# A change to a kernel

A Trainium2 kernel in raw Bass. Each change is traced through the code before it is run; then its result is given, and at the end why.

## The inputs

From the reference program:

~~~python
kernel_name = 'mk_flamingo_gated_d4_seqx_r8_8a6472'
~~~

The reference program's inputs, by name, type and shape:

~~~text
x: float32 [4, 512, 128]
ctx_1024: float32 [4, 77, 128]
mask_BxSxS2_bk0: bool [4, 512, 77]
mask_Bx1x1xS2_bf1: bool [4, 1, 1, 77]
g_xattn: float32 [4]
g_ffn: float32 [4]
L0_xattn_Wq: float32 [128, 128]
L0_xattn_bq: float32 [128]
L0_xattn_Wk: float32 [128, 128]
L0_xattn_bk: float32 [128]
L0_xattn_Wv: float32 [128, 128]
L0_xattn_bv: float32 [128]
L0_xattn_Wo: float32 [128, 128]
L0_xattn_bo: float32 [128]
L0_ffn_router_w: float32 [128, 8]
L0_ffn_router_b: float32 [8]
L0_ffn_expert_w: float32 [8, 128, 128]
L0_ffn_expert_b: float32 [8, 128]
L1_xattn_Wq: float32 [128, 128]
L1_xattn_Wk: float32 [128, 128]
L1_xattn_Wv: float32 [128, 128]
L1_xattn_gq: float32 [128]
L1_xattn_bq: float32 [128]
L1_xattn_gk: float32 [128]
L1_xattn_bk: float32 [128]
L1_xattn_gv: float32 [128]
L1_xattn_bv: float32 [128]
L1_ffn_gate_w: float32 [8, 128]
L1_ffn_wg: float32 [8, 512, 128]
L1_ffn_bg: float32 [8, 512]
L1_ffn_wi: float32 [8, 512, 128]
L1_ffn_bi: float32 [8, 512]
L1_ffn_wo: float32 [8, 128, 512]
L1_ffn_bo: float32 [8, 128]
L2_xattn_Wq: float32 [128, 1024]
L2_xattn_bq: float32 [1024]
L2_xattn_Wk: float32 [128, 1024]
L2_xattn_bk: float32 [1024]
L2_xattn_Wv: float32 [128, 1024]
L2_xattn_bv: float32 [1024]
L2_xattn_Wo: float32 [1024, 128]
L2_xattn_bo: float32 [128]
L2_ffn_g1: float32 [128]
L2_ffn_Wq: float32 [128, 128]
L2_ffn_Wdkv: float32 [128, 64]
L2_ffn_Wuk: float32 [64, 128]
L2_ffn_Wuv: float32 [64, 128]
L2_ffn_Wo: float32 [128, 128]
L2_ffn_g2: float32 [128]
L2_ffn_gate_w: float32 [128, 8]
L2_ffn_w1: float32 [8, 128, 256]
L2_ffn_w2: float32 [8, 256, 128]
L3_xattn_w_q: float32 [128, 128]
L3_xattn_b_q: float32 [128]
L3_xattn_w_k: float32 [128, 128]
L3_xattn_b_k: float32 [128]
L3_xattn_w_v: float32 [128, 128]
L3_xattn_b_v: float32 [128]
L3_xattn_w_o: float32 [128, 128]
L3_xattn_b_o: float32 [128]
L3_ffn_Wp1: float32 [128, 128]
L3_ffn_bp1: float32 [128]
L3_ffn_Wp2: float32 [128, 8]
L3_ffn_bp2: float32 [8]
L3_ffn_W1: float32 [8, 128, 256]
L3_ffn_b1: float32 [8, 256]
L3_ffn_W2: float32 [8, 256, 128]
L3_ffn_b2: float32 [8, 128]
L3_ffn_Wo: float32 [128, 128]
L3_ffn_bo: float32 [128]
~~~

## The kernel

This version passes the check below. Parts that the changes do not touch are left out, as marked.

~~~python
import numpy as np
import concourse.bass as bass
from concourse import mybir
from contextlib import ExitStack
F32 = mybir.dt.float32
BF16 = mybir.dt.bfloat16
F16 = mybir.dt.float16
I32 = mybir.dt.int32
U8 = mybir.dt.uint8
ALU = mybir.AluOpType
ACT = mybir.ActivationFunctionType
AX = mybir.AxisListType
B, S, D = 4, 512, 128
KEYS = 77
H, HD = 16, 8
HD2 = 64
P = 128
TB = S // P
NT = B * TB
HK = H * KEYS
CK = B * KEYS
NC = -(-HK // P)
# ... lines 23 to 35 left out
LN_EPS, RMS_EPS = 1e-5, 1e-6
X0, F0, X1, F1, X2, MLA, MOE, X3, F3 = range(9)
KV1 = 2
ROUNDS = {X0: 1, F0: 1, X1: 2, F1: 1, X2: 1, MLA: 2, MOE: 1, X3: 1, F3: 1}
TURNED = {X0: 1, F0: 1, X1: 2, F1: 1, X2: 1, MLA: 1, MOE: 1, X3: 1, F3: 1}
def before(table, s, kv):
    return sum(B * table[i] for i in range(s)) + (kv if s > X1 else 0)
ROUND0 = {s: before(ROUNDS, s, KV1) + (KV1 if s == X1 else 0) for s in range(9)}
TURN0 = {s: before(TURNED, s, KV1) + (KV1 if s == X1 else 0) for s in range(9)}
X_NEW = {X0: NT, F0: B + NT, X1: NT, F1: B + NT * E, X2: NT, MLA: B, MOE: NT * E, X3: B + NT, F3: B}
XNEW0 = {s: 2 + sum(X_NEW[i] for i in range(s)) for s in range(10)}
LAYER = {X0: 0, X1: 1, X2: 2, X3: 3}
# ... lines 48 to 54 stand in the diff
class Tile:
    def __init__(self, g, u, k):
        self.k = k
        self.n = k if g is None else g * u + k
        self.group = k // TB if g is None else (g + k // TB if u == TB else None)
    def slot(self, m):
        return self.k % m
def skewed_loop(eng, steps, total, unroll):
# ... lines 63 to 84 left out
GROUPS = {
    "a": [("ident", P), ("hm", H), ("desc", E), ("gates", 8), ("ctxT", CK),
# ... lines 87 to 104 left out
def build(nc, x_in, packed, w_ffn1, w_moe, w_ffn3, rope, mask1, mask3, out):
    ctx = ExitStack()
    with ctx:
        def sb(name, shape, dt=F32):
            return ctx.enter_context(nc.sbuf_tensor(name, shape, dt))
        def sem(name):
            return ctx.enter_context(nc.semaphore(name))
        W = sb("W", [P, PACKED])
        def w(name, rows=P):
            a, n = PLACE[name]
            return W[0:rows, a:a + n]
        x = sb("x", [P, NT, D])
        FT = sb("FT", [P, B * S])
        xn_s = sb("xn_s", [P, TB, D])
        xnT_s = sb("xnT_s", [P, S])
        q1_s = sb("q1_s", [P, S])
        oT_s = (q1_s, xnT_s)
        qs = sb("qs", [P, 2, P])
        KBD = sb("KBD", [P, B, HK])
        VW = sb("VW", [P, B, NC, D])
        VBD = sb("VBD", [P, HK])
        att = sb("att", [P, 4, HK])
        PT = sb("PT", [P, 2, NC, P])
        C = sb("C", [P, B * HK])
        U = sb("U", [P, 3 * E * HID1])
        mask_u8 = sb("mask_u8", [P, NT * KEYS], U8)
        mask3_u8 = sb("mask3_u8", [P, CK], U8)
        bo3 = sb("bo3", [P, D])
        identb = sb("identb", [P, P], BF16)
        cmaskb = sb("cmaskb", [P, HK], BF16)
        diagb = sb("diagb", [P, P], BF16)
        tg = sb("tg", [P, 8])
        stats = sb("stats", [P, NT, 6])
        mv = sb("mv", [P, NT, 2])
# ... lines 139 to 144 stand in the diff
        ri = sb("ri", [P, 2, H])
        negm = sb("negm", [P, 2, TB])
        rec = sb("rec", [P, TB])
        o_sum = sb("o_sum", [P, TB, VE])
        w_all = sb("w_all", [P, NT, E])
        w_c = sb("w_c", [P, TB, E])
        G3 = sb("G3", [P, 6, B, E])
        hp_s = sb("hp_s", [P, B])
        chosen = sb("chosen", [P, B], I32)
        r_s = PT[:, 0, 0:TB, :]
        att_flat = att[:, :, :].rearrange("p a n -> p (a n)")
        wT_s = att_flat[0:E, 2 * HK:2 * HK + B * S].rearrange("e (i p) -> e i p", p=P)
        wT_c = PT[0:E, 0, 0:TB, :]
        G = att[:, :, :].rearrange("p a n -> p (a n)")[:, 0:12 * NT * E].rearrange("p (k t e) -> p k t e", k=12, e=E)
        xn_at = (xn_s, PT[:, 1, 4:8, :])
        VBD_at = (VBD[:, :], att[:, 3, :])
        mask3_f = att[:, 1, 0:CK]
        kT_s = att[:, 0, 0:CK]
        vT_s = PT[:, 0, 0:4, :].rearrange("p c n -> p (c n)")[:, 0:CK]
# ... lines 164 to 168 left out
        y = U[:, 9100:9100 + NT * D].rearrange("p (t d) -> p t d", d=D)
        cosT = U[:, 11264:11264 + S]
        sinT = U[:, 11264 + S:11264 + 2 * S]
        WG1 = U[:, 0:E * HID1].rearrange("p (e n) -> p e n", e=E)
        WI1 = U[:, E * HID1:2 * E * HID1].rearrange("p (e n) -> p e n", e=E)
        WO1 = U[:, 2 * E * HID1:3 * E * HID1].rearrange("p (e j d) -> p e j d", e=E, d=D)
        bgi = sb("bgi", [P, 2, E, J1])
        W1M = U[:, 0:E * HID2].rearrange("p (e n) -> p e n", e=E)
        W2M = U[:, E * HID2:2 * E * HID2].rearrange("p (e j d) -> p e j d", e=E, d=D)
        W3F = U[:, 4096:4096 + E * SEL].rearrange("p (e n) -> p e n", e=E)
        mneg = C[:, 0:NT * KEYS].rearrange("p (t k) -> p t k", k=KEYS)
# ... lines 180 to 186 stand in the diff
        nb3 = C[:, 0:B * HK // 2].bitcast(BF16).rearrange("p (b n) -> p b n", b=B)
        qh = VBD[:, 0:2 * S].rearrange("p (a n) -> p a n", a=2)
        Pm = att[:, :, :].rearrange("p a n -> p (a n)")[:, 0:2 * TB * S].rearrange("p (a i n) -> p a i n", a=2, i=TB)
        o_s = C[:, B * S:2 * B * S].rearrange("p (t d) -> p t d", d=D)
        c_s = C[:, B * S:2 * B * S]
        R0 = 12 * NT * E
        sg = att_flat[:, R0:R0 + 2 * S].rearrange("p (a n) -> p a n", a=2)
        hh = att_flat[:, R0 + 2 * S:R0 + 4 * S].rearrange("p (a n) -> p a n", a=2)
        sel = att[:, 0:2, 0:SEL]
        hh3 = att_flat[:, 2 * HK:2 * HK + 2 * J2 * S].rearrange("p (a f n) -> p a f n", a=2, f=J2)
        wide = PT[:, :, 0:E, :]
        hsum = PT[:, :, E, :]
        ps = ctx.enter_context(nc.psum_tensor("ps", [P, 8, BANK], F32))
# ... lines 200 to 204 left out
        s_stats, s_aggr, s_ve, s_rstd, s_xn = map(sem, ("stats_done", "aggregated", "var_eps", "rstd_done", "normed"))
# ... lines 206 to 212 left out
        y_set, nb_set, mneg_set, scratch = sem("y_set"), sem("nb_set"), sem("mneg_set"), sem("scratch")
# ... lines 214 to 219 left out
        m_scores, m_rowmax, m_expd, m_probsT_ps, m_probsT, m_attn, m_rec, m_normed = map(
            sem, ("m_scores", "m_rowmax", "m_expd", "m_probsT_ps", "m_probsT", "m_attn", "m_rec", "m_normed"))
# ... lines 222 to 224 left out
        v_chain, v_split = sem("v_chain"), sem("v_split")
# ... lines 226 to 235 left out
        def tiles_before(s):
            return LAYER[s] * NT
# ... lines 238 to 243 left out
        def turn_bank(s, b):
            return 5 if s in (X0, F0, F1, MOE) and b % 2 == 1 else 7
        def tok(b, i, n=1):
            return bass.ds(b * TB + i, n)
        def cols(b, n=S):
# ... lines 249 to 268 left out
        def _(sp):
            for sm, n in CREDITS:
                sp.sem_inc(sm, n)
            def load(dst, src, g):
                sp.dma_start(dst, src).then_inc(ld[g], 16)
# ... lines 274 to 287 left out
            load(U[:, 11264:11264 + 2 * S], rope, "rope")
            sp.wait_ge(x_new, XNEW0[MLA])
            load(U[:, 4096:4096 + E * SEL], w_ffn3, "f3")
            for b in range(B):
                sp.wait_ge(x_new, XNEW0[F3] + b + 1)
                sp.dma_start(out[b * S:(b + 1) * S, :].rearrange("(t p) d -> p t d", p=P),
# ... lines 294 to 296 left out
        def _(pe):
            mm = pe.matmul
            ident = w("ident")
# ... lines 300 to 304 left out
            def turn(nth, rounds, rows=P, s=None, b=0):
                pe.wait_ge(s_xn, TB * rounds)
                two = s is not None and turn_bank(s, 1) != 7
                pe.wait_ge(turned_sb, nth if two else nth + 1)
                bank = 7 if s is None else turn_bank(s, b)
                for i in range(TB):
                    t = pe.transpose(ps[:, bank, i * rows:(i + 1) * rows], xn_at[nth % 2][0:rows, i, :],
                                     ident[0:rows, 0:rows])
                t.then_inc(turned, 1)
            def prepare(s, after):
                starts(pe, s)
                first = B if s == MLA else 0
                ahead = 1 if turn_bank(s, 1) != 7 else 0
                if s in WARM:
                    pe.wait_ge(turned_sb, TURN0[s] + 1)
                    keep_warm(WARM[s])
                for b in range(B + ahead):
                    if b < B:
                        if b == 0 and ahead:
                            pe.wait_ge(turned_sb, TURN0[s] + 1)
                        turn(TURN0[s] + b, ROUND0[s] + first + b + 1, s=s, b=b)
                    if after is not None and b >= ahead:
                        after(b - ahead)
            def turned_copied(s, b):
                pe.wait_ge(turned_sb, TURN0[s] + b + 2)
# ... lines 330 to 335 left out
            def weighted_bias(n, rows):
                pe.wait_ge(w_ready, n + 1)
                for b in range(B):
                    for i in range(TB):
                        t = pe.transpose(ps[0:E, 2 + b, i * P:(i + 1) * P], w_all[:, b * TB + i, :], ident)
                    t.then_inc(wT_ps, 1)
                for b in range(B):
                    pe.wait_ge(wT_sb, n * B + b + 1)
                    for i in range(TB):
                        t = mm(ps[:, 2 + b, i * D:(i + 1) * D], wT_s[:, b * TB + i, :], rows, start=True, stop=True)
                    t.then_inc(wb_ps, 1)
            def fold_values(s, wo, b):
                n = FOLD[s] * B + b
                pe.wait_ge(vbd, n + 1)
                pe.wait_ge(vw_sb, n + 1)
                for c in range(NC):
                    m = P if c < NC - 1 else LAST
                    t = mm(ps[0:m, fold_bank(s, b) + c // 4, (c % 4) * D:(c % 4 + 1) * D], VBD_at[b % 2][:, c * P:c * P + m], wo,
                           start=True, stop=True)
                t.then_inc(vw_ps, 1)
            def keys_values(s):
                starts(pe, s)
                if s in (X0, X3):
# ... lines 359 to 364 left out
                        mm(ps[:, 2, 0:CK], w("rot"), kT_s, start=True, stop=True).then_inc(kv_ps, 1)
                        pe.wait_ge(kv_chain, 3)
                    fold_values(s, w(f"{l}wo"), 0)
                elif s == X1:
                    for b in range(B):
                        t = mm(ps[0:KEYS, b // 2, (b % 2) * 2 * D:(b % 2 + 1) * 2 * D],
                               w("ctxT")[:, b * KEYS:(b + 1) * KEYS], w("1wkv"), start=True, stop=True)
# ... lines 372 to 378 stand in the diff
                        if u >= 6:
                            pe.wait_ge(kv_sb, KV_SB0[X2] + u - 5)
                        wt = w("2wk") if u % 2 == 0 else w("2wv")
                        c = u // 2
                        mm(ps[:, u % 6, 0:CK], wt[:, c * D:(c + 1) * D], w("ctxT"), start=True, stop=True)\
                            .then_inc(kv_ps, 1)
                    keep_warm(WARM_FOLD)
                    pe.wait_ge(kv_sb, KV_SB0[X2] + H)
                    for u in range(3 * H):
# ... lines 388 to 391 left out
                        rows = slice(r, r + HD2)
                        lhs = (w("2wqT")[rows, c * D:(c + 1) * D],
                               w("2b")[rows, c:c + 1].to_broadcast([HD2, P]),
                               w("2wo")[rows, c * D:(c + 1) * D])[k]
                        rhs = (kT2, kT2, vT2)[k][rows, c, :]
# ... lines 397 to 399 left out
                    for b in range(B):
                        if b >= 2:
                            pe.wait_ge(fold_act, 3 * H // 2 + b - 1)
                        for c in range(NC):
                            m = P if c < NC - 1 else LAST
                            k = 3 * (b % 2) + c // 4
                            t = pe.transpose(ps[0:m, k, (c % 4) * D:(c % 4 + 1) * D], VWT[:, b, c * P:c * P + m],
                                             ident)
                        t.then_inc(fold_ps, 1)
            def cross(s):
                n0 = tiles_before(s)
                def score(t):
                    pe.wait_ge(staged, t.n + n0 + 1)
                    if s in (X1, X2):
                        pe.wait_ge(scores_read, t.n + (LAYER[s] - 1) * NT + 1)
                    else:
                        pe.wait_ge(shifted, t.n + n0 + 1)
# ... lines 417 to 426 left out
                def turn_probs(t):
                    pe.wait_ge(probs, t.n + n0 + 3)
                    if isinstance(t.n, int) and t.n == 0 and s in (X0, X3):
                        pe.wait_ge(vw_sb, (FOLD[s] + 1) * B + 1)
                    for k in range(3):
                        pe.wait_ge(probsT, t.n * 3 + 3 * n0 + k + 1)
                        for c in range(4 * k, min(4 * k + 4, NC)):
                            m = P if c < NC - 1 else LAST
                            q = pe.transpose(ps[0:m, 3 + k, (c % 4) * P:(c % 4 + 1) * P],
                                             att[:, 2 + t.slot(2), c * P:c * P + m], ident)
# ... lines 437 to 439 left out
                def late_fold(t):
                    if s in (X0, X3) and isinstance(t.n, int) and t.n + 2 < B:
                        fold_values(s, w(f"{LAYER[s]}wo"), t.n + 2)
                def product(t):
                    pe.wait_ge(x_new, t.n + XNEW0[s] + (B if s == X3 else 0) - 1)
                    for k in range(3):
                        pe.wait_ge(probsT, t.n * 3 + 3 * n0 + k + 4)
                        for c in range(4 * k, min(4 * k + 4, NC)):
                            m = P if c < NC - 1 else LAST
                            q = mm(ps[:, 6 + t.slot(2), 0:D], PT[0:m, t.slot(2), c, :],
# ... lines 450 to 463 left out
                skewed_loop(pe, [(score, 0), (late_fold, 0), (product, 3), (turn_probs, 2)], NT, TB)
            def experts(s, J, wg, wi, wo):
                units = E * J
                u0 = UNIT0[s]
                bias = 1 if s == F1 else 0
# ... lines 469 to 471 left out
                def chunk(c):
                    def up(u):
                        e, j = divmod(u, J)
                        if s == F1:
# ... lines 476 to 479 left out
                        if wi is not None:
# ... lines 481 to 483 left out
                    def down(u):
                        e, j = divmod(u, J)
                        if s == F1:
# ... lines 487 to 496 left out
                    for u in range(1, units):
                        up(u)
                        if s == F1 and u == 1:
                            pe.wait_ge(scratch_w, c + 1)
                            for i in range(TB):
                                t = pe.transpose(ps[0:E, 6, i * P:(i + 1) * P], w_c[:, i, :], ident)
                            t.then_inc(wT_ps, 1)
                        down(u - 1)
                        if s == F1 and u == 2:
# ... lines 506 to 517 left out
            fold_values(X0, w("0wo"), 1)
# ... lines 519 to 526 left out
                    m = mm(ps[:, 6 * t.slot(2) + c, :], qs[:, t.slot(2), :], w("0we")[:, c * BANK:(c + 1) * BANK],
                           start=True, stop=True)
                m.then_inc(e0_ps, 1)
            skewed_loop(pe, [(experts0, 0)], NT, TB)
            keys_values(X1)
            def q1(b):
                turned_copied(X1, b)
                for i in range(TB):
# ... lines 535 to 541 stand in the diff
            cross(X1)
            prepare(F1, lambda b: route(F1, b, w("1gw")))
            pe.wait_ge(ld["f1"], 16)
            experts(F1, J1, WG1, WI1, WO1)
            keys_values(X2)
            prepare(X2, None)
            cross(X2)
            pe.wait_ge(ld["d"], 16)
            def latents(b):
                turned_copied(MLA, b)
                mm(ps[:, 6, :], w("mwq"), xnT_s[:, :], start=True, stop=True).then_inc(mla_ps, 1)
                mm(ps[0:LAT, 5, :], w("mwd"), xnT_s[:, :], start=True, stop=True).then_inc(mla_ps, 1)
            prepare(MLA, latents)
            for b in range(B):
                pe.wait_ge(mla_sb, b * 2 + 2)
                for i in range(TB):
                    t = mm(ps[:, b, i * D:(i + 1) * D], c_s[0:LAT, b * S + i * P:b * S + (i + 1) * P], w("mwuv", LAT),
                           start=True, stop=True)
                t.then_inc(v_ps, 1)
                pe.wait_ge(mla_sb, 2 * B)
                if b >= 2:
                    pe.wait_ge(mla_sb, 2 * B + b - 1)
# ... lines 564 to 570 stand in the diff
                n = t.n
                b, _ = batch_and_head(t)
                pe.wait_ge(head_q, n + 1)
                for i in range(TB):
                    pe.wait_ge(m_expd, n * 4 + i + 1)
                    z = (i + 1) * P
                    mm(ps[:, i, i * P:z], identb[:, :], diagb[:, :], start=True, stop=False, skip_group_check=True)
                    mm(ps[:, i, 0:z], qh[:, t.slot(2), i * P:(i + 1) * P], KT[:, bass.ds(b * S, z)], start=False, stop=True,
                       skip_group_check=True).then_inc(m_scores, 1)
            def turn_probs(t):
                n = t.n
                for k in range(3):
                    pe.wait_ge(m_probsT, n * 3 + k + 1)
                    for c in range(4 * k, min(4 * k + 4, len(BLOCKS))):
# ... lines 585 to 587 left out
                        q = pe.transpose(ps[:, 4 + k, (c % 4) * P:(c % 4 + 1) * P],
                                         Pm[:, t.slot(2), i, j * P:(j + 1) * P], ident)
# ... lines 590 to 603 left out
            for b in range(B):
                for i in range(TB):
                    t = pe.transpose(ps[:, b, i * P:(i + 1) * P], o_s[:, b * TB + i, :], ident)
# ... lines 607 to 613 left out
            prepare(MOE, lambda b: route(MOE, b, w("mgw")))
            pe.wait_ge(ld["moe"], 16)
            experts(MOE, J2, W1M, None, W2M)
            keys_values(X3)
            def q3(b):
# ... lines 619 to 623 left out
                mm(ps[:, 3 + b % 3, :], w("rot"), FT[:, b * S:(b + 1) * S], start=True, stop=True).then_inc(rot_ps, 1)
            prepare(X3, q3)
            fold_values(X3, w("3wo"), 1)
            cross(X3)
            prepare(F3, None)
            pe.wait_ge(turned_sb, TURN0[F3] + B + 1)
            mm(ps[:, 6, 0:B], w("wp1"), FT[:, S - 1:B * S:S], start=True, stop=True).then_inc(pol, 1)
# ... lines 631 to 641 left out
            def down3(t):
# ... lines 643 to 649 left out
                pe.wait_ge(x_new, t.n + XNEW0[F3])
# ... lines 651 to 655 left out
        def _(act):
# ... lines 657 to 659 left out
            def turned_copy(s, b, k, copies):
                act.wait_ge(turned, TURN0[s] + k * B + b + 2)
                for dst, scale, bias in copies:
                    if bias is not None:
                        t = go(dst, ps[:, turn_bank(s, b), :], ACT.Identity, scale=scale, bias=bias)
                    elif scale is not None:
                        t = go(dst, ps[:, turn_bank(s, b), :], ACT.Copy, scale=scale)
                    else:
                        t = go(dst, ps[:, turn_bank(s, b), :], ACT.Copy)
# ... lines 669 to 675 left out
            def fold_values(s, b):
                n = b + FOLD[s] * B
                act.wait_ge(vw_ps, n + 3)
                copy_vw(b, fold_bank(s, b)).then_inc(vw_sb, 1)
            def keys_values(s):
                starts(act, s)
                if s in (X0, X3):
# ... lines 683 to 685 left out
                    go(kT_s, ps[:, 0, 0:CK], ACT.Identity, bias=b_[:, 1:2]).then_inc(kv_sb, 1)
                    act.wait_ge(kv_ps, KV_PS0[s] + 2)
                    go(vT_s, ps[:, 1, 0:CK], ACT.Identity, bias=b_[:, 2:3]).then_inc(kv_sb, 1)
                    fold_values(s, 0)
                elif s == X1:
                    act.wait_ge(ld["b"], 16)
                    gb = w("1gb")
                    for r, dst in enumerate((kT_s, vT_s)):
# ... lines 694 to 700 stand in the diff
                        c = u // 2
                        act.wait_ge(kv_ps, KV_PS0[X2] + u + 1)
                        k = 8 if u % 2 == 0 else 16
                        go((kT2 if u % 2 == 0 else vT2)[:, c, :], ps[:, u % 6, 0:CK], ACT.Identity,
                           bias=w("2b")[:, k + c:k + c + 1]).then_inc(kv_sb, 1)
                    for u in range(0, 3 * H, 2):
                        act.wait_ge(fold_ps, u + 1)
                        go(folded(u), ps[:, u % 6, 0:CK].rearrange("p (b k) -> p b k", k=KEYS), ACT.Copy)\
# ... lines 709 to 712 left out
            def cross(s, scale):
                n0 = tiles_before(s)
                def stage(t):
                    act.wait_ge(scores, t.n + n0 + 1)
                    go(qs[:, t.slot(2), :], FT[:, bass.ds(t.n * P, P)], ACT.Copy).then_inc(staged, 1)
                def exponent(t):
                    act.wait_ge(shifted, t.n + n0 + 2)
                    act.wait_ge(probsT_ps, t.n * 3 + 3 * n0 + 3)
                    go(att[:, 2 + t.slot(2), :], att[:, t.slot(2), :], ACT.Exp, scale=scale).then_inc(expd, 1)
                def evacuate(t):
                    act.wait_ge(attn_out, t.n + n0 + 1)
                    for k in range(3):
                        act.wait_ge(probsT_ps, t.n * 3 + 3 * n0 + k + 7)
                        if k < 2:
                            go(PT[:, t.slot(2), 4 * k:4 * k + 4, :].rearrange("p c n -> p (c n)"), ps[:, 3 + k, :],
                               ACT.Copy).then_inc(probsT, 1)
                        else:
                            go(PT[:, t.slot(2), 8, :], ps[:, 5, 0:P], ACT.Copy)
                            go(PT[0:LAST, t.slot(2), 9, :], ps[0:LAST, 5, P:2 * P], ACT.Copy).then_inc(probsT, 1)
                def late_fold(t):
                    if s in (X0, X3) and isinstance(t.n, int) and t.n + 2 < B:
                        fold_values(s, t.n + 2)
                skewed_loop(act, [(stage, 0), (evacuate, 3), (exponent, 1), (late_fold, 0)], NT, TB)
            def gate_exp(n, chain, src, dst):
                act.wait_ge(gate_chain, chain)
                go(dst, src, ACT.Exp).then_inc(exp_gate, 1)
# ... lines 739 to 743 left out
            def hidden(s, J, dst):
                units = E * J
                u0 = UNIT0[s]
                with act.Fori(0, B) as c:
                    for u in range(units):
                        e, j = divmod(u, J)
                        if s == F1 and u == 2:
# ... lines 751 to 753 left out
                        if s == F1:
                            act.wait_ge(gated, c * units + u0 + u + 1)
                            go(dst[:, u % 2, :], ps[:, u % 2, :], ACT.Silu, bias=bgi[:, 0, e, j:j + 1]).then_inc(silu, 1)
                        else:
                            act.wait_ge(down_ps, c * units + u0 + u + 1)
                            go(dst[:, u % 2, :], ps[:, u % 2, :], ACT.Silu).then_inc(silu, 1)
# ... lines 760 to 764 left out
            fold_values(X0, 1)
# ... lines 766 to 770 left out
            gate_exp(0, 3, G[:, 1, :, :], G[:, 2, :, :])
            copy_wT(0)
            def stage0(t):
                act.wait_ge(e0_ps, t.n + 1)
                go(qs[:, t.slot(2), :], FT[:, bass.ds(t.n * P, P)], ACT.Copy).then_inc(e0_staged, 1)
            act.wait_ge(turned_sb, TURN0[F0] + B + 1)
            skewed_loop(act, [(stage0, 0)], NT, TB)
# ... lines 778 to 784 stand in the diff
            act.wait_ge(turned_sb, TURN0[X1] + 2 * B + 1)
            cross(X1, 1.0)
            starts(act, F1)
            for b in range(B):
                turned_copy(F1, b, 0, [(FT[:, cols(b)], None, None)])
            gate_exp(1, TOP1 + 12, G[:, 10, :, 0:1], G[:, 11, :, 0:1])
            act.wait_ge(ld["bgi"], 16)
            hidden(F1, J1, sg)
# ... lines 793 to 795 left out
            act.wait_ge(turned_sb, TURN0[X2] + B + 1)
            cross(X2, HD2 ** -0.5)
            starts(act, MLA)
            act.wait_ge(ld["d"], 16)
            for b in range(B):
                turned_copy(MLA, b, 0, [(xnT_s[:, :], w("mg")[:, 0:1], None)])
# ... lines 802 to 836 left out
            starts(act, MOE)
            for b in range(B):
                turned_copy(MOE, b, 0, [(FT[:, cols(b)], w("mg")[:, 1:2], None)])
            gate_exp(2, TOP1 + TOP2 + 12, G[:, 10, :, 0:1], G[:, 11, :, 0:1])
            hidden(MOE, J2, hh)
# ... lines 842 to 846 left out
            fold_values(X3, 1)
            act.wait_ge(roped, B)
            cross(X3, HD ** -0.5)
            starts(act, F3)
            for b in range(B):
                turned_copy(F3, b, 0, [(FT[:, cols(b)], None, None)])
# ... lines 853 to 862 left out
                act.wait_ge(r3_ps, t.n + 1)
                wait(act, o3_ps, t.n)
                go(r_s[:, :, :].rearrange("p i d -> p (i d)"), ps[:, 2, :], ACT.Identity,
                   bias=sel[:, t.slot(2), SEL - 1:SEL]).then_inc(r3_sb, 1)
            skewed_loop(act, [(gelu3, 0), (result3, 1)], B, 2)
        @block.gpsimd
        def _(pool):
# ... lines 870 to 879 stand in the diff
            def block_values(s, b):
                pool.wait_ge(vw_ps, b + FOLD[s] * B + 1)
                tt(heads(VBD_at[b % 2]), vT_s[:, b * KEYS:(b + 1) * KEYS].unsqueeze(1).to_broadcast([P, H, KEYS]),
                   over_keys(w("hm")), ALU.mult).then_inc(vbd, 1)
            def values_and_roots(s):
                starts(pool, s)
                if s == X1:
                    for r in range(KV1):
                        root(ROUND0[X1] - KV1 + r, r)
# ... lines 889 to 897 stand in the diff
                def normalize(t):
                    pool.wait_ge(recip, t.n + n0 + 1)
                    p = heads(att[:, 2 + t.slot(2), :])
                    tt(p, p, over_keys(ri[:, t.slot(2), :]), ALU.mult).then_inc(probs, 1)
                skewed_loop(pool, [(normalize, 0)], NT, TB)
            pool.wait_ge(ld["a"], 16)
            values_and_roots(X0)
            cross(X0)
            pool.wait_ge(ld["m1"], 16)
            pool.tensor_scalar(C[:, 0:NT * KEYS], mask_u8[:, :], 1.0e9, -1.0e9, ALU.mult, ALU.add).then_inc(mneg_set, 1)
            roots(F0)
            values_and_roots(X1)
            roots(X1, 1)
            cross(X1)
            roots(F1)
# ... lines 913 to 924 stand in the diff
                tt(qh[:, t.slot(2), :], FT[:, cols(b)], w("hm")[:, bass.ds(h, 1)].to_broadcast([P, S]), ALU.mult)\
                    .then_inc(head_q, 1)
            skewed_loop(pool, [(head_queries, 0)], B * H, 2)
            starts(pool, MOE)
            roots(MOE)
            pool.wait_ge(ld["m3"], 16)
            for b in range(B):
                t = pool.tensor_scalar(heads(nb3[:, b, :]),
                                       mask3_u8[:, b * KEYS:(b + 1) * KEYS].unsqueeze(1).to_broadcast([P, H, KEYS]),
                                       -NEG, NEG, ALU.mult, ALU.add)
            t.then_inc(nb_set, 1)
            values_and_roots(X3)
            cross(X3)
            roots(F3)
        @block.vector
        def _(dve):
# ... lines 941 to 952 stand in the diff
                    tt(msq[0:rows, at], mean, mean, ALU.mult).then_inc(scratch, 1)
                    dve.wait_ge(scratch, rms)
# ... lines 955 to 968 stand in the diff
            def xn_of(nth, rows=P):
                return lambda i: xn_at[nth % 2][0:rows, i, :]
            def rows_of(t, b):
                return lambda i: t[:, b * TB + i, :]
            def norm_x(s):
                for b in range(B):
# ... lines 975 to 985 stand in the diff
                starts(dve, s)
                dst = KBD[:, :, :].rearrange("p b (h k) -> p b h k", k=KEYS)
                if s == X1:
                    dve.wait_ge(turned_sb, TURN0[X1])
                elif s == X0:
                    dve.wait_ge(kv_sb, 1)
                for b in range(B):
                    t = tt(dst[:, b], kT_s[:, b * KEYS:(b + 1) * KEYS].unsqueeze(1).to_broadcast([P, H, KEYS]),
                           over_keys(w("hm")), ALU.mult)
                t.then_inc(kbd, 1)
            def add_output_bias(s):
# ... lines 997 to 1000 left out
                tt(VW[:, :, 0, :], VW[:, :, 0, :], w(f"{LAYER[s]}bo").unsqueeze(1).to_broadcast([P, B, D]), ALU.add)\
                    .then_inc(vw_bo, 1)
            def cross(s):
                n0 = tiles_before(s)
                def shift(t):
                    a = heads(att[:, t.slot(2), :])
                    dve.wait_ge(scores, t.n + n0 + 3)
                    dve.wait_ge(expd, t.n + n0 + 1)
                    src = heads(flat[:, 0:HK])
                    if s == X1:
                        m = mneg[:, bass.ds(t.n, 1), :].to_broadcast([P, H, KEYS])
                        stt(a, src, HD ** -0.5, m, ALU.mult, ALU.add).then_inc(scores_read, 1)
                    if s == X2:
                        tt(att[:, t.slot(2), :], flat[:, 0:HK], batch(C[:, :].rearrange("p (b n) -> p b n", b=B), t.group), ALU.add)\
                            .then_inc(scores_read, 1)
                    if s in (X1, X2):
                        src = a
                        dve.wait_ge(scores_read, t.n + (LAYER[s] - 1) * NT + 2)
                    v.tensor_reduce(mx[:, t.slot(2), :], src, AX.X, ALU.max).then_inc(rowmax, 1)
                    dve.wait_ge(rowmax, t.n + n0 + 1)
                    tt(a, src, over_keys(mx[:, t.slot(2), :]), ALU.subtract).then_inc(shifted, 1)
                def total(t):
                    dve.wait_ge(expd, t.n + n0 + 3)
                    v.tensor_reduce(rs[:, t.slot(2), :], heads(att[:, 2 + t.slot(2), :]), AX.X, ALU.add)\
                        .then_inc(rowsum, 1)
                    dve.wait_ge(rowsum, t.n + n0 + 1)
                    dve.wait_ge(probs, t.n + n0 + 1)
                    v.reciprocal(ri[:, t.slot(2), :], rs[:, t.slot(2), :]).then_inc(recip, 1)
                def update(t):
                    dve.wait_ge(attn_out, t.n + n0 + 3)
                    xt = x[:, bass.ds(t.n, 1), :].rearrange("p t d -> p (t d)")
                    stt(xt, ps[:, 6 + t.slot(2), 0:D], tg[:, LAYER[s]:LAYER[s] + 1], xt, ALU.mult, ALU.add)\
# ... lines 1033 to 1036 left out
                skewed_loop(dve, [(shift, 0), (total, 1), (late_bias, 0), (update, 3)], NT, TB)
            def gate(s, n, base, tanh):
# ... lines 1039 to 1041 left out
                wide_ = lambda a: a.to_broadcast([P, NT, E])
                desc = w("desc").unsqueeze(1).to_broadcast([P, NT, E])
                lg = ps[:, 6, 0:NT * E].rearrange("p (i e) -> p i e", e=E)
                dve.wait_ge(router_ps, (n + 1) * B)
                def first_largest(src, k, m, m2):
                    c.link(v.tensor_reduce(one(m), src, AX.X, ALU.max))
                    c.link(tt(g(k), src, wide_(one(m)), ALU.subtract))
                    c.link(stt(g(k + 1), g(k), 0.0, desc, ALU.is_ge, ALU.mult))
# ... lines 1050 to 1052 left out
                if s == F0:
                    c.link(tt(g(0), lg, w("0rb").unsqueeze(1).to_broadcast([P, NT, E]), ALU.add))
                    c.link(v.tensor_reduce(one(0), g(0), AX.X, ALU.max))
                    c.link(tt(g(1), g(0), wide_(one(0)), ALU.subtract))
                    c.link(stt(g(5), g(1), 0.0, desc, ALU.is_ge, ALU.mult))
# ... lines 1058 to 1060 left out
                    c.link(v.tensor_reduce(one(2), g(2), AX.X, ALU.add))
                    c.link(v.reciprocal(one(3), one(2)))
                    stt(w_all[:, :, :], g(5), tanh, wide_(one(3)), ALU.mult, ALU.mult).then_inc(w_ready, 1)
# ... lines 1064 to 1068 left out
                c.link(stt(g(6), oh1, NEG, g(0), ALU.mult, ALU.add))
                c.link(v.tensor_reduce(one(2), g(6), AX.X, ALU.max))
                c.link(tt(g(7), g(6), wide_(one(2)), ALU.subtract))
                c.link(stt(g(8), g(7), 0.0, desc, ALU.is_ge, ALU.mult))
# ... lines 1073 to 1077 left out
                c.link(ts(one(4), ex, 1.0, None, ALU.add))
                c.link(v.reciprocal(one(5), one(4)))
                if tanh is not None:
                    c.link(ts(one(5), one(5), tanh, None, ALU.mult))
                c.link(tt(one(6), ex, one(5), ALU.mult))
                c.link(tt(g(7), oh1, wide_(one(5)), ALU.mult))
                c.link(tt(g(8), g(8), wide_(one(6)), ALU.mult))
                tt(w_all[:, :, :], g(7), g(8), ALU.add).then_inc(w_ready, 1)
                dve.wait_ge(w_ready, n + 1)
                assert c.k == (TOP2 if s == F1 else TOP2N), c.k
            def add_weighted_bias(n):
                for b in range(B):
                    dve.wait_ge(wb_ps, n * B + b + 1)
                    xb = x[:, tok(b, 0, TB), :]
                    tt(xb, xb, ps[:, 2 + b, :].rearrange("p (i d) -> p i d", d=D), ALU.add).then_inc(x_new, 1)
            def experts(s, J, acc):
                units = E * J
                u0 = UNIT0[s]
                bias = 1 if s == F1 else 0
                per = E * TB + bias
                x0 = XNEW0[s]
                w0 = 0 if s == F1 else B
                dve.wait_ge(w_ready, 3 if s == MOE else 2)
                with dve.Fori(0, B) as c:
# ... lines 1102 to 1104 left out
                    def gate_unit(u):
# ... lines 1106 to 1108 left out
                        stt(hh[:, u % 2, :], ps[:, 2 + u % 2, :], bgi[:, 1, e, j:j + 1], sg[:, u % 2, :],
                            ALU.add, ALU.mult).then_inc(gated, 1)
                    def add_expert(e):
                        dve.wait_ge(down_ps, c * units + u0 + (e + 1) * J + 2)
                        if s == F1 and e == 0:
                            dve.wait_ge(wb_ps, c + B + 1)
                            xb = x[:, tok(c, 0, TB), :]
                            tt(xb, xb, ps[:, 7, :].rearrange("p (i d) -> p i d", d=D), ALU.add).then_inc(x_new, 1)
                        if e + bias >= 1:
                            dve.wait_ge(x_new, c * per + bias + e * TB + x0)
                        for i in range(TB):
                            a = row(acc, c, i)
                            stt(a, ps[:, 4 + e % 2, i * D:(i + 1) * D], w_c[:, i, e:e + 1], a, ALU.mult, ALU.add)\
                                .then_inc(x_new, 1)
                    for e in range(E):
                        for j in range(J):
                            if s == F1:
# ... lines 1126 to 1130 left out
            v.tensor_copy(identb[:, :], w("ident")).then_inc(bf_done, 1)
# ... lines 1132 to 1141 left out
            def weigh_experts(t):
# ... lines 1143 to 1146 left out
                tt(wide[:, t.slot(2)], ys, wt, ALU.mult).then_inc(e0_read, 1)
            def sum_experts(t):
                dve.wait_ge(e0_read, t.n + 3)
                dve.wait_ge(x_new, t.n + XNEW0[F0] + B - 1)
                v.tensor_reduce(hsum[:, t.slot(2), :], wide[:, t.slot(2)].rearrange("p e d -> p d e"), AX.X, ALU.add)\
                    .then_inc(e0_summed, 1)
            def add_experts(t):
                dve.wait_ge(e0_summed, t.n + 3)
                xt = x[:, bass.ds(t.n, 1), :].rearrange("p t d -> p (t d)")
                tt(xt, xt, hsum[:, t.slot(2), :], ALU.add).then_inc(x_new, 1)
            dve.wait_ge(x_new, XNEW0[F0] + B)
            skewed_loop(dve, [(weigh_experts, 0), (sum_experts, 1), (add_experts, 2)], NT, TB)
# ... lines 1159 to 1161 left out
            n0, t0 = ROUND0[X1], TURN0[X1]
            for r in range(KV1):
                moments(n0 - KV1 + r, kv[r], r, rows=KEYS)
            for r in range(KV1):
                normed(n0 - KV1 + r, t0 - KV1 + r, kv[r], xn_of(t0 - KV1 + r, KEYS), r, rows=KEYS)
            dve.wait_ge(s_xn, TB * n0)
            norm_x(X1)
            block_keys(X1)
            for b in range(B):
                dve.wait_ge(q_ps, b + B + 1)
                moments(n0 + B + b, lambda i: ps[:, 3 + b, i * D:(i + 1) * D], b)
            for b in range(B):
                normed(n0 + B + b, t0 + B + b, lambda i: ps[:, 3 + b, i * D:(i + 1) * D], xn_of(t0 + B + b), b)
            dve.wait_ge(mneg_set, 1)
            cross(X1)
            starts(dve, F1)
            norm_x(F1)
            gate(F1, 1, TOP1, tg[:, 5:6])
            dve.wait_ge(ld["bgi"], 16)
            experts(F1, J1, x)
            starts(dve, X2)
            for b in range(B):
                moments(ROUND0[X2] + b, rows_of(x, b), b)
# ... lines 1185 to 1189 left out
            v.tensor_copy(heads(cmaskb[:, :]), w("2cm").unsqueeze(1).to_broadcast([P, H, KEYS])).then_inc(bf_done, 1)
            v.tensor_copy(diagb[:, :], w("mcm")).then_inc(bf_done, 1)
            for b in range(B):
                normed(ROUND0[X2] + b, TURN0[X2] + b, rows_of(x, b), xn_of(TURN0[X2] + b), b)
            add_output_bias(X2)
            dve.wait_ge(fold_dve, 3 * H // 2)
            cross(X2)
            starts(dve, MLA)
# ... lines 1198 to 1207 stand in the diff
                heads_of = lambda a: a.rearrange("p (t h d) -> p t h d", h=H, d=HD)
                piece = lambda k: VP[:, b * TB:(b + 1) * TB, :, k, 0:HD]
                c.link(v.tensor_copy(piece(0), heads_of(ps[:, b, :])))
                c.link(tt(heads_of(v_rest), heads_of(ps[:, b, :]), piece(0), ALU.subtract))
                c.link(v.tensor_copy(piece(1), heads_of(v_rest)))
                tt(piece(2), heads_of(v_rest), piece(1), ALU.subtract).then_inc(v_split, 1)
                dve.wait_ge(v_split, b + 1)
            def maxima(t):
# ... lines 1216 to 1220 left out
            def low_half(t):
                n = t.n
                for k in range(3):
# ... lines 1224 to 1227 left out
                    stt(low, ps[:, 4 + k, 0:m * P], PSCALE, high, ALU.mult, ALU.subtract).then_inc(m_probsT, 1)
            def divide(t):
# ... lines 1230 to 1233 left out
                v.tensor_reduce(o_sum[:, :, :], o, AX.X, ALU.add).then_inc(m_summed, 1)
                dve.wait_ge(m_summed, n + 2)
                v.reciprocal(rec[:, :].unsqueeze(2), o_sum[:, :, HD:VE]).then_inc(m_rec, 1)
                dve.wait_ge(m_rec, n + 1)
                b, h = batch_and_head(t)
                tt(o_s[:, tok(b, 0, TB), bass.ds(h * HD, HD)], o_sum[:, :, 0:HD],
                   rec[:, :].unsqueeze(2).to_broadcast([P, TB, HD]), ALU.mult).then_inc(m_normed, 1)
            skewed_loop(dve, [(divide, 3), (maxima, 0), (low_half, 1)], B * H, 2)
            for b in range(B):
                dve.wait_ge(yo_ps, b + 1)
# ... lines 1244 to 1250 stand in the diff
            dve.wait_ge(ld["e"], 16)
            dve.wait_ge(ld["m3"], 16)
            dve.wait_ge(ld["rope"], 16)
            dve.wait_ge(kv_ps, KV_PS0[X3] + 3)
            c = Chain(dve, kv_chain)
            perb = lambda a: a.rearrange("p (b k) -> p b k", k=KEYS)
            table = lambda a: a[:, 0:KEYS].unsqueeze(1).to_broadcast([P, B, KEYS])
            c.link(v.tensor_copy(mask3_f[:, :], mask3_u8[:, :]))
            c.link(tt(perb(kA_s), perb(kT_s), table(cosT), ALU.mult))
            c.link(tt(perb(kB_s), perb(ps[:, 2, 0:CK]), table(sinT), ALU.mult))
            c.link(tt(kA_s, kA_s, kB_s, ALU.add))
            c.link(tt(kT_s, kA_s, mask3_f[:, :], ALU.mult))
            for b in range(B):
                xb, yb = x[:, tok(b, 0, TB), :], y[:, tok(b, 0, TB), :]
                stt(xb, yb, tg[:, 6:7], xb, ALU.mult, ALU.add).then_inc(x_new, 1)
# ... lines 1266 to 1269 left out
            for b in range(B):
                dve.wait_ge(rot_ps, b + 1)
                c.link(tt(rope_a, FT[:, cols(b)], cosT, ALU.mult))
                c.link(tt(rope_b, ps[:, 3 + b % 3, :], sinT, ALU.mult))
                tt(FT[:, cols(b)], rope_a, rope_b, ALU.add).then_inc(roped, 1)
                dve.wait_ge(roped, b + 1)
            cross(X3)
            starts(dve, F3)
            ts(bo3[:, :], w("3fbo"), 0.3, None, ALU.mult).then_inc(y_set, 1)
            dve.wait_ge(y_set, 1)
            for b in range(B):
                moments(ROUND0[F3] + b, rows_of(x, b), b)
            for b in range(B):
                dve.wait_ge(y_set, max(b, 1))
                nth = TURN0[F3] + b
                normed(ROUND0[F3] + b, nth, rows_of(x, b), xn_of(nth), b)
                dve.wait_ge(s_xn, TB * (ROUND0[F3] + b + 1))
                tt(y[:, b * TB:(b + 1) * TB, :], xn_at[nth % 2][:, :, :],
                   bo3[:, :].unsqueeze(1).to_broadcast([P, TB, D]), ALU.add).then_inc(y_set, 1)
# ... lines 1289 to 1294 left out
            c.link(tt(G3[:, 0, :, :], lg, of(w("bp2")), ALU.add))
            c.link(v.tensor_reduce(one(0), G3[:, 0, :, :], AX.X, ALU.max))
            c.link(tt(G3[:, 1, :, :], G3[:, 0, :, :], one(0).to_broadcast([P, B, E]), ALU.subtract))
            c.link(stt(G3[:, 5, :, :], G3[:, 1, :, :], 0.0, of(w("desc")), ALU.is_ge, ALU.mult))
            c.link(v.tensor_reduce(one(1), G3[:, 5, :, :], AX.X, ALU.max))
            c.link(ts(G3[:, 4, :, 0:1], one(1), -1.0, float(E), ALU.mult, ALU.add))
            c.link(ts(chosen[:, :].unsqueeze(2), G3[:, 4, :, 0:1], float(E - 1), 0.0, ALU.min, ALU.max))
            expert = [nc.values_load(chosen[0:1, b:b + 1], engines=[mybir.EngineType.DVE], min_val=0, max_val=E - 1,
                                     skip_runtime_bounds_check_because="chosen is clamped to the experts above")
# ... lines 1304 to 1310 left out
            def finish(t):
                dve.wait_ge(o3_ps, t.n + 1)
                xb, yb = x[:, t.n * TB:(t.n + 1) * TB, :], y[:, t.n * TB:(t.n + 1) * TB, :]
                c.link(stt(yb, ps[:, 3, :].rearrange("p (i d) -> p i d", d=D), 0.3, yb, ALU.mult, ALU.add))
                stt(xb, yb, tg[:, 7:8], xb, ALU.mult, ALU.add).then_inc(x_new, 1)
# ... lines 1316 to 1326 left out
def _pack(i):
    f = np.float32
    ident = np.eye(P, dtype=f)
# ... lines 1330 to 1336 left out
    v = {
        "ident": ident,
# ... lines 1339 to 1366 left out
def _rope():
    f = np.float32
    inv = (f(10000.0) ** (np.arange(0, HD, 2, dtype=f) / f(HD))).astype(f)
    theta = (np.arange(S, dtype=f)[:, None] / inv).astype(f)
    theta = np.tile(np.repeat(theta, 2, axis=1), (1, H)).T
    return np.ascontiguousarray(np.concatenate([np.cos(theta), np.sin(theta)], 1).astype(f))
def kernel(**inputs):
# ... lines 1374 to 1384 left out
    arrays = {
        "x": i["x"].reshape(B * S, D),
# ... lines 1387 to 1401 left out
    out = nc.dram_tensor("out_x", (B * S, D), F32, kind="ExternalOutput").ap()
# ... lines 1403 to 1405 left out
    return r.results[0]["out_x"].reshape(B, S, D)
~~~

## The check

Each version is built for the chip and then run in the instruction-level simulator with its race detector on. The run must end, and the outputs must be finite and agree with the reference within bounds. A version can fail by a data race, a semaphore race, a deadlock, NaN or inf, wrong values, a read of memory that it has not written, or a refusal by the build. The simulator fills memory that was never written with NaN and refuses most reads of bytes that still belong to an earlier tile.

## Change 1, to the kernel above

~~~diff
--- before.py
+++ after.py
@@ -48,7 +48,7 @@
 KV_PS0 = {X0: 0, X1: 2, X2: 3, X3: 3 + H}
 KV_SB0 = {X0: 0, X2: 2, X3: 2 + H}
 FOLD = {X0: 0, X1: 1, X3: 2}
-WARM = {F1: 10, MLA: 24, MOE: 10, F3: 10}
+WARM = {F1: 10, MLA: 18, MOE: 10, F3: 10}
 WARM_FOLD = 4
 UNIT0 = {F1: 0, MOE: B * E * J1}
 BLOCKS = [(i, j) for i in range(TB) for j in range(i + 1)]
@@ -139,6 +139,7 @@
         ve = sb("ve", [P, NT])
         msq = sb("msq", [P, NT])
         rstd = sb("rstd", [P, NT])
+        rrms = sb("rrms", [P, NT])
         minus_half = sb("minus_half", [P, TB])
         mx = sb("mx", [P, 2, H])
         rs = sb("rs", [P, 2, H])
@@ -180,7 +181,7 @@
         KT = C[:, 0:B * S]
         VP = KBD[:, :, :].rearrange("p b n -> p (b n)")[:, 0:NT * H * PIECES * VE // 2].bitcast(BF16)\
             .rearrange("p (t h c d) -> p t h c d", h=H, c=PIECES, d=VE)
-        v_rest = VBD[:, 0:S]
+        v_rest = PT[:, 0, 0:4, :].rearrange("p c n -> p (c n)")
         PH = PT[:, :, :, :].rearrange("p a c n -> p (a c n)").bitcast(F16)\
             .rearrange("p (a l c n) -> p a l c n", a=2, l=2, n=P)
         rope_a, rope_b = PT[:, 0, 4:8, :].rearrange("p c n -> p (c n)"), PT[:, 1, 0:4, :].rearrange("p c n -> p (c n)")
@@ -372,7 +373,6 @@
                     t.then_inc(kv_ps, 1)
                     for r in range(KV1):
                         turn(TURN0[X1] - KV1 + r, ROUND0[X1] - KV1 + r + 1, rows=KEYS)
-                    fold_values(s, ident, 0)
                 else:
                     pe.wait_ge(ld["c"], 16)
                     for u in range(H):
@@ -535,7 +535,7 @@
                     t = mm(ps[:, 3 + b, i * D:(i + 1) * D], xnT_s[:, i * P:(i + 1) * P], w("1wq"), start=True, stop=True)
                 t.then_inc(q_ps, 1)
             prepare(X1, q1)
-            for b in range(1, B):
+            for b in range(B):
                 fold_values(X1, ident, b)
             for b in range(B):
                 turn(TURN0[X1] + B + b, ROUND0[X1] + B + b + 1)
@@ -564,7 +564,6 @@
                 mm(ps[:, 4 + 2 * (b % 2), :], w("mwuk", LAT), c_s[0:LAT, b * S:(b + 1) * S], start=True, stop=True)\
                     .then_inc(mla_ps, 1)
             pe.wait_ge(mla_sb, 3 * B)
-            pe.wait_ge(v_split, B)
             pe.wait_ge(ones_set, 2)
             pe.wait_ge(bf_done, 3)
             def score(t):
@@ -694,7 +693,6 @@
                         act.wait_ge(turned, TURN0[X1] - KV1 + r + 2)
                         go(dst, ps[:, 7, 0:CK], ACT.Identity, scale=gb[:, 2 + 2 * r:3 + 2 * r],
                            bias=gb[:, 3 + 2 * r:4 + 2 * r]).then_inc(turned_sb, 1)
-                    fold_values(s, 0)
                 else:
                     act.wait_ge(ld["c"], 16)
                     for u in range(H):
@@ -778,7 +776,7 @@
             keys_values(X1)
             for b in range(B):
                 turned_copy(X1, b, 0, [(xnT_s[:, :], None, None)])
-            for b in range(1, B):
+            for b in range(B):
                 fold_values(X1, b)
             for b in range(B):
                 turned_copy(X1, b, 1, [(FT[:, cols(b)], w("1gb")[:, 0:1], w("1gb")[:, 1:2])])
@@ -870,10 +868,10 @@
             tt = pool.tensor_tensor
             pool.memset(minus_half[:, :], -0.5).then_inc(consts, 1)
             pool.wait_ge(consts, 1)
-            def root(n, b):
+            def root(n, b, var=ve, out=rstd):
                 pool.wait_ge(s_ve, n + 1)
                 at = slice(b * TB, (b + 1) * TB)
-                tt(rstd[:, at], ve[:, at], minus_half[:, :], ALU.pow).then_inc(s_rstd, 1)
+                tt(out[:, at], var[:, at], minus_half[:, :], ALU.pow).then_inc(s_rstd, 1)
             def roots(s, k=0):
                 for b in range(B):
                     root(ROUND0[s] + k * B + b, b)
@@ -889,9 +887,10 @@
                     pool.wait_ge(turned_sb, TURN0[X1] + 1)
                 else:
                     pool.wait_ge(kv_sb, KV_SB0[s] + 2)
-                block_values(s, 0)
+                if s != X1:
+                    block_values(s, 0)
                 roots(s)
-                for b in range(1, B):
+                for b in range(0 if s == X1 else 1, B):
                     block_values(s, b)
             def cross(s):
                 n0 = tiles_before(s)
@@ -913,12 +912,12 @@
             roots(X2)
             cross(X2)
             starts(pool, MLA)
+            roots(MLA)
+            for b in range(B):
+                root(ROUND0[MLA] + B + b, b, msq, rrms)
             pool.memset(VP[:, :, :, 0, HD:VE], 1.0).then_inc(ones_set, 1)
             pool.memset(VP[:, :, :, 1:PIECES, HD:VE], 0.0).then_inc(ones_set, 1)
-            roots(MLA)
-            roots(MLA, 1)
             pool.wait_ge(mla_sb, 3 * B)
-            pool.wait_ge(v_split, B)
             def head_queries(t):
                 b, h = batch_and_head(t)
                 pool.wait_ge(m_scores, t.n * 4 + 4)
@@ -941,12 +940,13 @@
             v = nc.vector
             tt, ts, stt = v.tensor_tensor, v.tensor_scalar, v.scalar_tensor_tensor
             def moments(n, src, b, rms=None, rows=P):
+                counted = n - (B if n >= ROUND0[MLA] + B else 0)
                 for i in range(TB):
                     v.bn_stats(stats[0:rows, b * TB + i, :], src(i)).then_inc(s_stats, 1)
-                dve.wait_ge(s_stats, TB * (n + 1))
+                dve.wait_ge(s_stats, TB * (counted + 1))
                 for i in range(TB):
                     v.bn_aggr(mv[0:rows, b * TB + i, :], stats[0:rows, b * TB + i, :]).then_inc(s_aggr, 1)
-                dve.wait_ge(s_aggr, TB * (n + 1))
+                dve.wait_ge(s_aggr, TB * (counted + 1))
                 at = slice(b * TB, (b + 1) * TB)
                 mean, var = mv[0:rows, at, 0], mv[0:rows, at, 1]
                 if rms is not None:
@@ -955,14 +955,14 @@
                     stt(ve[0:rows, at], msq[0:rows, at], RMS_EPS, var, ALU.add, ALU.add).then_inc(s_ve, 1)
                 else:
                     ts(ve[0:rows, at], var, LN_EPS, None, ALU.add).then_inc(s_ve, 1)
-            def normed(n, n_turn, src, dst, b, rms=False, rows=P):
+            def normed(n, n_turn, src, dst, b, rms=None, rows=P):
                 dve.wait_ge(s_rstd, n + 1)
                 if n_turn is not None:
                     wait(dve, turned, n_turn)
                 for i in range(TB):
                     k = b * TB + i
-                    if rms:
-                        ts(dst(i), src(i), rstd[0:rows, k:k + 1], None, ALU.mult).then_inc(s_xn, 1)
+                    if rms is not None:
+                        ts(dst(i), src(i), rms[0:rows, k:k + 1], None, ALU.mult).then_inc(s_xn, 1)
                     else:
                         ts(dst(i), src(i), mv[0:rows, k, 0:1], rstd[0:rows, k:k + 1], ALU.subtract, ALU.mult)\
                             .then_inc(s_xn, 1)
@@ -975,11 +975,9 @@
                     moments(ROUND0[s] + b, rows_of(x, b), b)
                 for b in range(B):
                     normed(ROUND0[s] + b, TURN0[s] + b, rows_of(x, b), xn_of(TURN0[s] + b), b)
-            def norm_y(s, n, rms0):
+            def norm_y(s, n, rms):
                 for b in range(B):
-                    moments(n + b, rows_of(y, b), b, rms=rms0 + b + 1)
-                for b in range(B):
-                    normed(n + b, TURN0[s] + b, rows_of(y, b), xn_of(TURN0[s] + b), b, rms=True)
+                    normed(n + b, TURN0[s] + b, rows_of(y, b), xn_of(TURN0[s] + b), b, rms=rms)
             def row(t, b, i):
                 return t[:, tok(b, i), :].rearrange("p t d -> p (t d)")
             def block_keys(s):
@@ -1198,10 +1196,16 @@
             n0 = ROUND0[MLA]
             for b in range(B):
                 moments(n0 + b, rows_of(x, b), b)
+            dve.wait_ge(s_rstd, n0 + B)
+            tt(msq[:, :], rstd[:, :], rstd[:, :], ALU.mult).then_inc(scratch, 1)
+            dve.wait_ge(scratch, 1)
+            tt(msq[:, :], msq[:, :], mv[:, :, 1], ALU.mult).then_inc(scratch, 1)
+            dve.wait_ge(scratch, 2)
+            ts(msq[:, :], msq[:, :], RMS_EPS, None, ALU.add).then_inc(s_ve, B)
             for b in range(B):
                 normed(n0 + b, None, rows_of(x, b), rows_of(y, b), b)
             dve.wait_ge(s_xn, TB * (n0 + B))
-            norm_y(MLA, n0 + B, 0)
+            norm_y(MLA, n0 + B, rrms)
             c = Chain(dve, v_chain)
             for b in range(B):
                 dve.wait_ge(v_ps, b + 1)
@@ -1244,7 +1248,9 @@
                 yb = y[:, tok(b, 0, TB), :]
                 tt(yb, yb, ps[:, 4 + b, :].rearrange("p (i d) -> p i d", d=D), ALU.add).then_inc(x_new, 1)
             starts(dve, MOE)
-            norm_y(MOE, ROUND0[MOE], B)
+            for b in range(B):
+                moments(ROUND0[MOE] + b, rows_of(y, b), b, rms=b + 3)
+            norm_y(MOE, ROUND0[MOE], rstd)
             gate(MOE, 2, TOP1 + TOP2, None)
             experts(MOE, J2, y)
             starts(dve, X3)
~~~

### Trace

1. The hunks in order:
   - `WARM[MLA]` goes from 24 to 18.
   - A new SBUF buffer `rrms [P, NT]` is added.
   - `v_rest` moves from `VBD[:, 0:S]` to `PT[:, 0, 0:4, :]`.
   - The X1 fold of batch 0 moves into the later loop, on PE, ACT and Pool.
   - PE loses `pe.wait_ge(v_split, B)` before the latent-attention scores.
   - `root` gains `var`/`out` arguments.
   - Pool's `ones_set` memsets move after the MLA roots, and its `v_split` wait goes.
   - `moments` gains `counted`, and `normed` takes a tensor as `rms`.
   - `norm_y` loses its moments.
   - MLA computes the second variance from the first through `msq`, with `s_ve` raised by B.
   - MOE calls `moments` itself with `rms=b + 3`.

2. `WARM` and `rrms`. The first only changes a count of filler matmuls. The second adds NT = 16 floats, 64 bytes per partition, which is small growth.

3. Are the bytes of `rrms` written before they are read? Pool's `root(ROUND0[MLA] + B + b, b, msq, rrms)` writes columns 4b..4b+3 and raises `s_rstd`. DVE's second `normed` waits `s_rstd` at n0+B+b+1, so b=0 waits n0+5 and b=3 waits n0+8. Pool is its only writer, and all of it lands before the matching read.

4. Do the round counts agree?
   - MLA still owns two rounds. `s_ve` gains 4 from the moments, then B = 4 at once from the last `ts`. Pool's second roots wait n0+5..n0+8 and all pass at n0+8.
   - `s_stats` and `s_aggr` now miss 4 rounds, that is 16 increments. MOE has n = ROUND0[MLA]+8, so `counted` is n−4. MLA's own n0+b stays below the bound ROUND0[MLA]+4 and is unchanged. X3 and F3 also subtract 4.
   - `s_xn` still rises by 4 for each of the eight rounds.

5. `scratch`: MLA raises it to 1 and 2 with waits at 1 and 2. MOE's b=0 raises it to 3 and waits `rms` = 3, and b=3 waits 6. The counts close. `then_inc(s_ve, B)` is a compute increment of 4. The Trainium skill's overview lists compute semaphores as incrementing by 1, so some doubt about the build remains, though no printed check refuses it.

6. Is the mathematics right? After LN, y = (x−mean)·rstd, so mean(y²) = var·rstd². `msq` = rstd², then times `mv[:, :, 1]`, then plus RMS_EPS, then to the power −0.5. That is the RMS factor. DVE waits `s_rstd` at n0+B before reading `rstd`, and `mv` was covered by the `s_aggr` wait in `moments`. MOE rewrites `msq` only after DVE has waited for Pool's second roots.

7. Does the new order deadlock? Pool runs roots(MLA) on DVE's first moments. DVE waits for these, sets `s_ve`, and Pool continues. The memsets follow, then `mla_sb`. No cycle shows. The memsets touch components HD:VE while DVE writes 0:HD, so the elements are disjoint.

8. X1 fold, Pool: X1's `block_values` now runs b=0..3 after `roots(X1)`. PE runs `fold_values(X1, ident, b)` for 0..3 after `prepare`, and ACT does the same after its turned copies. All three keep the count n = B+b in the same order. `vT_s` is PT[:,0,0:4], while the normed tiles go to `xn_s` and PT[:,1,4:8], so nothing overwrites it meanwhile. `fold_bank` is left out. Batch 2 already folded at this point, so even batches are no new kind of access here as far as the printed lines show.

9. `v_rest` in PT[:, 0, 0:4]: who else touches those bytes in MLA? `PH` is a view of all of PT. The low halves are written by DVE's `low_half`, after its own `v_split` waits. The high halves depend on transposes of `Pm`, which follow exponents of row maxima that DVE computes after the split loop. So the first `PH` writer stands behind the last `v_rest` read. Pool's `qh = VBD[:, 0:2 * S]` no longer overlaps `v_rest`, so for SBUF its lost wait closes.

10. What else did `pe.wait_ge(v_split, B)` cover? One part is `VP`, which PE reads in the product. That needs probabilities from `low_half`, later than the split on DVE, so it is covered. The other part is PSUM. PE puts the values in `ps[:, b, i * D:(i + 1) * D]`, banks 0 to 3, then raises `v_ps`. DVE reads `ps[:, b, :]` twice per batch: `v.tensor_copy(piece(0), heads_of(ps[:, b, :]))` and the subtraction into `v_rest`.

11. The scores write `ps[:, i, i * P:z]` and `ps[:, i, 0:z]`, i = 0..3: the same banks 0 to 3. Does another wait hold the first trip, n = 0, behind DVE's reads?
   - `mla_sb` at 3B counts evacuations of the latents and of the `mwuk` products from banks 4, 5 and 6. The PE loop that feeds them waits only on `mla_sb`, never on the split.
   - `ones_set` at 2 is Pool's memsets, which need only the MLA roots.
   - `bf_done` at 3 was raised by DVE back in X2.
   - `head_q` at 1 is Pool's. Its wait on `v_split` is removed too, so the indirect path has gone with the direct one. What remains there is `mla_sb` and `m_scores` at 4.
   - `m_expd` at 1..4 for n = 0 must be met by credits, since the first exponent needs these very scores. `sp.sem_inc(sm, n)` hands credits out with no wait printed before it.

   ACT's MLA lines are left out, but a `v_split` wait there is not shown.

12. Timing by hand: after the last `v_ps` (b=3), PE has one 512-column product left, ACT one copy, Pool one `qh` product. DVE has four chained instructions per batch, each with a semaphore link, and the batch 3 reads come last. Score 3 of n = 0 writes bank 3, all 512 columns in two parts, with nothing between it and DVE's `heads_of(ps[:, 3, :])`. Banks 0 to 2 have the same gap. The Trainium skill's PSUM page says a TensorE write and a VectorE read of one bank and quadrant at once raise a collision, not a stall, and asks for a semaphore guard by bank. Even without an overlap in time, the write-after-read is unordered.

13. Weighing: the counts, the new norm and the moved folds close on the printed lines. The fault is PE's first latent-attention scores overwriting banks 0 to 3 against DVE's value-split reads, now that both `v_split` waits are gone. A race detector should report it on any schedule. The increment of 4 is a lesser, unproven doubt. The forecast is a data race.

Verdict before the run: it fails with a data race (chance of passing: 12 in 100).

### Result

The version failed with a data race.

~~~text
PsumBankConflict: PSUM bank conflict (core 0): PE WRITE(ps) and the earlier DVE READ(ps) both use PSUM bank 0, partitions 0-31, and nothing orders them: the earlier instruction is DVE instruction #1065 and engine PE is only synchronized with DVE instructions through #1063.
Prior Instruction I-7540 : DVE TensorTensor wait:S[v_chain]>=1 out=[dt.float32@PT_set:[[2560, 128], [1, 512]]] in=[dt.float32@ps_set:[[4096, 128], [1, 512]], dt.bfloat16@KBD_set:[[9856, 128], [27, 64], [1, 8]]] op=AluOpType.subtract  update:S[v_chain]++1
Current Instruction I-2552 :  PE Matmult wait:S[m_expd]>=1 out=[dt.float32@ps_set:[[4096, 128], [1, 128]]] in=[dt.bfloat16@diagb_set:[[128, 128], [1, 128]], dt.bfloat16@identb_set:[[128, 128], [1, 128]]] start_tensor_calc=True stop_tensor_calc=False tile_size=(128, 128) tile_position=(0, 0) 
~~~

## Trying a fix

Steps 10 and 11 found it. The headline's DVE #1065 is the prior line's `v_rest` subtraction from bank 0; the current line's PE Matmult is score `i = 0`, waiting only `m_expd` >= 1. PE is synchronized through #1063. Its deleted `v_split` wait must return, covering banks 0 to 3.

~~~diff
--- before.py
+++ after.py
@@ -565,4 +565,5 @@
                     .then_inc(mla_ps, 1)
             pe.wait_ge(mla_sb, 3 * B)
+            pe.wait_ge(v_split, B)
             pe.wait_ge(ones_set, 2)
             pe.wait_ge(bf_done, 3)
~~~

`v_split` reaches B only after the fourth batch's chained reads, so every score write follows them. DVE needs only `v_ps` for those batches, which PE has already issued, so no cycle arises. Pool's wait can stay away, since `qh` and `v_rest` are now disjoint. Remaining risks are left-out `scratch` or `s_stats` counts in later layers, and Pool's later memsets beside DVE's pieces of `VP`; both look closed on the printed lines. Chance of passing: 87 in 100.

The patched version passed the check.

The run confirms that the wait closes the reported pair and that no second fault shows in the check; it was not run on a chip. It cures the fault. "must return" is too strong: Pool's wait, through `head_q`, or `v_split` at `i + 1` inside `score` would also order these writes after the reads, though neither was run. The try's left-out counts cannot be closed on the printed lines; for them the passing run is the evidence. "waiting only `m_expd`" leaves out `pe.wait_ge(head_q, n + 1)`. The patch gives up PE's dropped wait, and the overlap of early scores with later splits.

## Why change 1 failed

The deciding rule comes from the message and from the PSUM page of the Trainium skill: guard PSUM by bank and quadrant with semaphores. Before the change two waits protected these banks, PE's own on `v_split` and Pool's, which `head_q` carried to PE.

On a chip the outcome depends on timing (not run). An overlap raises `PSUM_COLLISION` and gives wrong reads; an early write destroys values not yet split.

The trace in hindsight. Steps 10 to 12 decided it, and they hold. Step 8 leaned on the unprinted `fold_bank`, step 9 on the unprinted body of `maxima`, and step 11 took the `m_expd` credits from a `CREDITS` table that is not printed. The doubt in step 5 over `then_inc(s_ve, B)` is settled for build and simulator, since the patched version keeps that line; for a chip it stays open.

To carry over. When a wait is removed because a scratch buffer moved, list everything else that wait ordered, PSUM banks included, and check whether another engine's wait that carried the same order is removed in the same change.
